# A change to a kernel

A Trainium2 kernel in Tile for eight cores. Each change is traced through the code before it is run; then its result is given, and at the end why.

## The inputs

From the reference program:

~~~python
kernel_name = 'mk_macaron_d1_jaxref_r4_64ac9c'
~~~

The reference program's inputs, by name, type and shape, before any split over the cores:

~~~text
L0_attn_x: bfloat16 [8, 512, 512]
L0_attn_Wq: bfloat16 [512, 512]
L0_attn_Wk: bfloat16 [512, 512]
L0_attn_Wv: bfloat16 [512, 512]
L0_attn_Wo: bfloat16 [512, 512]
L0_ffn_w_gate_up: bfloat16 [4096, 512]
L0_ffn_w_proj: bfloat16 [512, 2048]
~~~

## The kernel

This version passes the check below.

~~~python
from concourse import mybir
import concourse.bass as bass
from concourse.libnrt import PhysicalAddress, get_dma_mask_from_physical, logical_to_physical_core_id
AX = ("core_a", "core_b", "hbm")
GROUPS = [list(range(8))]
def input_shard_spec():
    return {
        "L0_attn_x": (AX, None, None),
        "L0_ffn_w_gate_up": (AX, None),
        "L0_ffn_w_proj": (None, AX),
    }
def kernel(tc, ins, outs):
    nc = tc.nc
    bf, f32, u16 = mybir.dt.bfloat16, mybir.dt.float32, mybir.dt.uint16
    A, AF, X = mybir.AluOpType, mybir.ActivationFunctionType, mybir.AxisListType.X
    out = outs[0]
    from contextlib import ExitStack
    with ExitStack() as st:
        cp = st.enter_context(tc.sbuf_pool(name="cp", bufs=1))
        wk = st.enter_context(tc.sbuf_pool(name="wk", bufs=2))
        zp = st.enter_context(tc.sbuf_pool(name="zp", bufs=8))
        pp_ = st.enter_context(tc.sbuf_pool(name="pp", bufs=4))
        hp_ = st.enter_context(tc.sbuf_pool(name="hp", bufs=3))
        mm = st.enter_context(tc.psum_pool(name="mm", bufs=3))
        at = st.enter_context(tc.psum_pool(name="at", bufs=2))
        tpp = st.enter_context(tc.psum_pool(name="tpp", bufs=1))
        sst = ExitStack()
        sp = sst.enter_context(tc.sbuf_pool(name="sp", bufs=1))
        wnp = sst.enter_context(tc.sbuf_pool(name="wnp", bufs=2))
        wgu = sp.tile([128, 4, 512], bf, name="wgu")
        gsrc = ins["L0_ffn_w_gate_up"].rearrange("(a p) d -> p a d", p=128)
        xt = cp.tile([128, 4, 512], bf, name="xt")
        xsrc = ins["L0_attn_x"][0].rearrange("(a p) d -> p a d", p=128)
        wpj = sp.tile([128, 4, 256], bf, name="wpj")
        nc.sync.dma_start(out=wgu[:, 0, :], in_=gsrc[:, 0, :])
        nc.scalar.dma_start(out=xt[:, 0:2, :], in_=xsrc[:, 0:2, :])
        nc.sync.dma_start(out=wgu[:, 1:4, :], in_=gsrc[:, 1:4, :])
        nc.scalar.dma_start(out=wpj[:], in_=ins["L0_ffn_w_proj"].rearrange("(a p) h -> p a h", p=128))
        nc.sync.dma_start(out=xt[:, 2:4, :], in_=xsrc[:, 2:4, :])
        ident = cp.tile([128, 128], bf, name="ident")
        nc.gpsimd.memset(ident[:], 1.0)
        nc.gpsimd.affine_select(out=ident[:], in_=ident[:], pattern=[[1, 128]], compare_op=A.is_equal, fill=0.0, base=0, channel_multiplier=-1)
        mhalf = cp.tile([128, 1], f32, name="mhalf")
        nc.gpsimd.memset(mhalf[:], -0.5)
        ones = cp.tile([128, 1], bf, name="ones")
        nc.gpsimd.memset(ones[:], 1.0)
        smask = cp.tile([128, 256], f32, name="smask")
        nc.gpsimd.memset(smask[:], 0.0)
        nc.gpsimd.affine_select(out=smask[:], in_=smask[:], pattern=[[1, 256]], compare_op=A.is_ge, fill=1e30, base=0, channel_multiplier=-1)
        nc.gpsimd.affine_select(out=smask[:], in_=smask[:], pattern=[[-1, 256]], compare_op=A.is_ge, fill=1e30, base=128, channel_multiplier=1)
        col = cp.tile([128, 2], f32, name="col")
        nc.gpsimd.memset(col[:], -0.25)
        for r in range(4):
            nc.gpsimd.memset(col[32 * r : 32 * r + 16, 1:2], 0.0)
        nc.gpsimd.tensor_scalar(col[:, 0:1], col[:, 1:2], -1.0, -0.25, A.mult, A.add)
        qsel = (col[:, 0:1], col[:, 1:2])
        guw = [cp.tile([128, 8, 4, 128], bf, name=f"guw{p}") for p in range(4)]
        wpw = [cp.tile([128, 8, 512], bf, name=f"wpw{p}") for p in range(2)]
        mine = [sp.tile([128, 512], bf, name=f"mine{p}") for p in range(6)]
        def quant(w4, wq):
            def v(x):
                return x.rearrange("p (a g) e -> p a g e", a=4)
            def bc(x):
                return x.rearrange("p (a g) -> p a g", a=4).unsqueeze(3).to_broadcast([128, 4, 2, 64])
            s = wnp.tile([128, 8], f32, name="q_s")
            nc.vector.tensor_reduce(s[:].rearrange("p (a g) -> p a g", a=4), w4, X, A.add, apply_absolute_value=True)
            ab = wnp.tile([128, 8, 64], bf, name="q_ab")
            nc.vector.tensor_scalar(v(ab[:].bitcast(u16)), w4.bitcast(u16), 0x7FFF, None, A.bitwise_and)
            sc = wnp.tile([128, 8], bf, name="q_sc")
            nc.vector.tensor_scalar(sc[:], s[:], 1.0 / 64, 1e-8, A.mult, A.max)
            th = wnp.tile([128, 8], bf, name="q_th")
            nc.vector.tensor_scalar(th[:], sc[:], 0.5, None, A.mult)
            yield
            sg = wnp.tile([128, 8, 64], bf, name="q_sg")
            nc.vector.scalar_tensor_tensor(v(sg[:].bitcast(u16)), w4.bitcast(u16), 0x8000, bc(sc[:].bitcast(u16)), A.bitwise_and, A.bitwise_or)
            yield
            nc.vector.tensor_tensor(v(ab[:]), v(ab[:]), bc(th[:]), A.is_gt)
            nc.vector.tensor_tensor(wq[:], ab[:], sg[:], A.mult)
            yield
        wT = {}
        wn = {}
        def wd(n, behind=True):
            wT[n] = cp.tile([128, 4, 512], bf, name="t" + n)
            wn[n] = wnp.tile([128, 4, 512], bf, name="n" + n, tag="wn")
            if behind:
                nc.gpsimd.memset(wn[n][:, 0, 0:1], 0.0)
            nc.sync.dma_start(out=wn[n][:], in_=ins["L0_attn_" + n].rearrange("(a p) d -> p a d", p=128))
        def wt(n, a):
            tp = at.tile([128, 4, 128], bf, name="tpw", tag="S")
            for k in range(4):
                nc.tensor.transpose(tp[:, k, :], wn[n][:, a, k * 128 : k * 128 + 128], ident[:])
            nc.scalar.copy(wT[n][:, :, a * 128 : a * 128 + 128], tp[:])
        cst = ExitStack()
        cc = cst.enter_context(tc.collective(replica_groups=GROUPS, shared_outs=[g[:] for g in guw] + [w[:] for w in wpw], sems=6))
        def ln_stats(src):
            stt = wk.tile([128, nc.vector.BN_STATS_DIM], f32, name="ln_s")
            nc.vector.bn_stats(stt[:], src)
            mv = wk.tile([128, 2], f32, name="ln_mv")
            nc.vector.bn_aggr(mv[:], stt[:])
            rs = wk.tile([128, 1], f32, name="ln_r")
            nc.gpsimd.tensor_scalar(rs[:], mv[:, 1:2], 1e-5, None, A.add)
            nc.gpsimd.tensor_tensor(rs[:], rs[:], mhalf[:], A.pow)
            return mv, rs
        def ln_norm(src, tag="ln_x", stats=None):
            mv, rs = stats or ln_stats(src)
            xn = wk.tile([128, 512], bf, name="ln_x", tag=tag)
            eng = nc.vector if stats else nc.gpsimd
            eng.tensor_scalar(xn[:], src, mv[:, 0:1], rs[:], A.subtract, A.mult)
            return xn
        def ln_T(xn, dst):
            tp = mm.tile([128, 4, 128], bf, name="tpl", tag="mm")
            for k in range(4):
                nc.tensor.transpose(tp[:, k, :], xn[:, k * 128 : k * 128 + 128], ident[:])
            with tc.high_priority(offset=200):
                nc.scalar.copy(dst[:], tp[:])
        xnT = [cp.tile([128, 4, 128], bf, name=f"xnT{q}") for q in range(4)]
        xaT = [cp.tile([128, 4, 128], bf, name=f"xaT{q}") for q in range(4)]
        xbT = [cp.tile([128, 4, 128], bf, name=f"xbT{q}") for q in range(4)]
        wqs = {}
        def quantise(p):
            wqs[p] = wnp.tile([128, 8, 64], bf, name="q_w")
            w = wgu[:, p, :] if p < 4 else wpj[:, :, (p - 4) * 128 : (p - 3) * 128]
            yield from quant(w.rearrange("p (a g e) -> p a g e", e=64, a=4) if p < 4 else w.rearrange("p a (g e) -> p a g e", e=64), wqs[p])
        def ship(p):
            tp = tpp.tile([128, 4, 128], bf, name="tp", tag="tp")
            wqf = wqs[p][:].rearrange("p g e -> p (g e)")
            for k in range(4):
                nc.tensor.transpose(tp[:, k, :], wqf[:, k * 128 : k * 128 + 128], ident[:])
            nc.scalar.copy(mine[p][:].rearrange("p (k h) -> p k h", k=4), tp[:])
            dst = guw[p][:].rearrange("p r k h -> p r (k h)") if p < 4 else wpw[p - 4][:]
            cc.remote_dma_broadcast_einops(dst, mine[p][:], remote_sem=cc.sems[p], repeat="R p f -> S p R f")
        def arrived(p):
            cc.wait_inc(cc.sems[p], 16, acquire=[guw[p][:] if p < 4 else wpw[p - 4][:]])
        x1 = cp.tile([128, 4, 512], f32, name="x1")
        y = cp.tile([128, 4, 512], bf, name="y")
        Q = [[cp.tile([128, 4, 128], bf, name=f"Q{v}{q}") for q in range(4)] for v in range(2)]
        K = [cp.tile([128, 4, 128], bf, name=f"K{q}") for q in range(4)]
        V = [cp.tile([128, 32, 17], bf, name=f"V{q}") for q in range(4)]
        for q in range(4):
            nc.gpsimd.memset(V[q][:, :, 16:17], 1.0)
        deferred = []
        def defer(n, fn):
            deferred.append([n, fn])
        def tick():
            for d in list(deferred):
                d[0] -= 1
                if d[0] <= 0:
                    deferred.remove(d)
                    d[1]()
        def ffn(q, xT, res, dst, nxt, silu=False):
            eps = (4 if silu else 16) * 1.1920929e-07
            h = hp_.tile([128, 16, 128], bf, name="h")
            sq = hp_.tile([128, 16, 128], bf, name="sq")
            for p in range(4):
                for c in (0, 2):
                    ps = mm.tile([128, 4, 128], f32, name="ps_gu", tag="mm")
                    for i, slot in enumerate((c, c + 1, c + 4, c + 5)):
                        for k in range(4):
                            nc.tensor.matmul(ps[:, i, :], guw[p][:, slot, k, :], xT[:, k, :], start=k == 0, stop=k == 3)
                    hs = slice(4 * p + c, 4 * p + c + 2)
                    g = wk.tile([128, 2, 128], f32, name="g")
                    with tc.high_priority(offset=200):
                        if silu:
                            nc.scalar.activation(g[:], ps[:, 0:2, :], AF.Silu)
                        else:
                            th = wk.tile([128, 2, 128], f32, name="th")
                            nc.scalar.activation(th[:], ps[:, 0:2, :], AF.Tanh, scale=0.5)
                            nc.vector.scalar_tensor_tensor(g[:], th[:], 1.0, ps[:, 0:2, :], A.add, A.mult)
                        nc.vector.tensor_tensor(h[:, hs, :], ps[:, 2:4, :], g[:], A.mult)
                    nc.gpsimd.tensor_tensor(sq[:, hs, :], h[:, hs, :], h[:, hs, :], A.mult)
                    yield
            iv = wk.tile([128, 1], f32, name="iv")
            if nxt is None and q == 3:
                ss = mm.tile([128, 1], f32, name="ss", tag="mm")
                for half in range(2):
                    ds = slice(half * 256, half * 256 + 256)
                    ps = mm.tile([128, 256], f32, name="ps_dn", tag="mm")
                    for i in range(16):
                        j = 2 * (i % 8) + i // 8
                        nc.tensor.matmul(ps[:], h[:, 4 * (j % 4) + j // 4, :], wpw[i // 8][:, i % 8, ds], start=i == 0, stop=i == 15)
                    if half == 0:
                        for j in range(16):
                            nc.tensor.matmul(ss[:], sq[:, j, :], ones[:], start=j == 0, stop=j == 15)
                        nc.vector.tensor_scalar(iv[:], ss[:], 1.0 / 512, eps, A.mult, A.add)
                        nc.gpsimd.tensor_tensor(iv[:], iv[:], mhalf[:], A.pow)
                    nc.vector.scalar_tensor_tensor(dst[:, q, ds], ps[:], iv[:], res[:, q, ds], A.mult, A.add)
                    yield
                send(3)
                send(4)
                return
            ps = mm.tile([128, 512], f32, name="ps_dn", tag="mm")
            for i in range(16):
                j = 2 * (i % 8) + i // 8
                nc.tensor.matmul(ps[:], h[:, 4 * (j % 4) + j // 4, :], wpw[i // 8][:, i % 8, :], start=i == 0, stop=i == 15)
                if i == 11:
                    ss = mm.tile([128, 1], f32, name="ss", tag="mm")
                    for j in range(16):
                        nc.tensor.matmul(ss[:], sq[:, j, :], ones[:], start=j == 0, stop=j == 15)
                    nc.vector.tensor_scalar(iv[:], ss[:], 1.0 / 512, eps, A.mult, A.add)
                    nc.gpsimd.tensor_tensor(iv[:], iv[:], mhalf[:], A.pow)
                if i % 4 == 3 and i < 15:
                    yield
            nc.vector.scalar_tensor_tensor(dst[:, q, :], ps[:], iv[:], res[:, q, :], A.mult, A.add)
            if nxt is None:
                defer(1, lambda: send(q))
            if nxt is not None:
                xn = ln_norm(dst[:, q, :])
                defer(5, lambda: ln_T(xn, nxt))
            yield
        def chain():
            yield from ffn(2, xnT[2], xt, x1, xaT[2])
            yield from ffn(3, xnT[3], xt, x1, xaT[3])
            for q in range(4):
                yield from ffn(q, xbT[q], x1, y, None)
        fgen = chain()
        def F(n=1):
            for _ in range(n):
                next(fgen, None)
                tick()
        def kq(q, n):
            ps = mm.tile([128, 4, 128], f32, name="ps_qk", tag="mm")
            for t in range(4):
                for k in range(4):
                    nc.tensor.matmul(ps[:, t, :], wT[n][:, k, t * 128 : t * 128 + 128], xaT[q][:, k, :], start=k == 0, stop=k == 3)
            with tc.high_priority(offset=200):
                if n == "Wk":
                    nc.scalar.copy(K[q][:], ps[:])
                else:
                    nc.vector.tensor_scalar(Q[0][q][:], ps[:], qsel[0], None, A.mult)
                    nc.scalar.activation(Q[1][q][:], ps[:], AF.Copy, scale=qsel[1])
        def vv(q):
            ps = mm.tile([128, 512], f32, name="ps_v", tag="mm")
            for k in range(4):
                nc.tensor.matmul(ps[:], xaT[q][:, k, :], wT["Wv"][:, k, :], start=k == 0, stop=k == 3)
            with tc.high_priority(offset=200):
                nc.scalar.copy(V[q][:, :, 0:16], ps[:].rearrange("p (h d) -> p h d", d=16))
        P, PT, ao, nm, S = {}, {}, {}, {}, {}
        def kbs(q):
            return [q - 1, q] if q else [0]
        def scores(q, t):
            if t == 0:
                nm[q] = wk.tile([128, 32], f32, name="nm")
                ao[q] = wk.tile([128, 512], bf, name="ao")
            for i in range(2):
                S[i] = at.tile([128, 4, 256], f32, name=f"S{i}", tag="S")
            for v in range(2):
                for i, kb in enumerate(kbs(q)):
                    for r in range(4):
                        rs = slice(32 * r, 32 * r + 32)
                        nc.tensor.matmul(S[r // 2][:, 2 * (r % 2) + v, i * 128 : i * 128 + 128], Q[v][q][rs, t, :], K[kb][rs, t, :], start=True, stop=True, tile_position=(32 * r, 0))
        def softmax(q, t, hp):
            W = 128 * len(kbs(q))
            P[q, t, hp] = pp_.tile([128, 4, 256], bf, name="P")
            for hh in range(4):
                h = 8 * t + 4 * hp + hh
                m = nm[q][:, h : h + 1]
                Z = zp.tile([128, 256], f32, name="Z")
                nc.vector.tensor_tensor_reduce(
                    out=Z[:, 0:W], in0=S[hp][:, hh, 0:W], in1=smask[:, 256 - W : 256],
                    scale=1.0, scalar=3e38, op0=A.add, op1=A.min, accum_out=m,
                )
                nc.scalar.activation(P[q, t, hp][:, hh, 0:W], Z[:, 0:W], AF.Exp, bias=m, scale=-1.0)
        def trans(q, t, hp):
            nk = len(kbs(q))
            pt = tpp.tile([128, 8, 128], bf, name="pt", tag="tp")
            for hh in range(4):
                for i in range(nk):
                    nc.tensor.transpose(pt[:, hh * nk + i, :], P[q, t, hp][:, hh, i * 128 : i * 128 + 128], ident[:])
            PT[q, t, hp] = pp_.tile([128, 8, 128], bf, name="PT")
            eng = nc.vector.tensor_copy if hp == 0 or nk == 1 else nc.scalar.copy
            with tc.high_priority(offset=200):
                eng(PT[q, t, hp][:, 0 : 4 * nk, :], pt[:, 0 : 4 * nk, :])
        def values(q, t):
            nk = len(kbs(q))
            pv = mm.tile([128, 8, 17], f32, name="pv", tag="mm")
            for h8 in range(8):
                for i, kb in enumerate(kbs(q)):
                    nc.tensor.matmul(pv[:, h8, :], PT[q, t, h8 // 4][:, h8 % 4 * nk + i, :], V[kb][:, 8 * t + h8, :], start=i == 0, stop=i == nk - 1)
            with tc.high_priority(offset=200):
                rc = wk.tile([128, 8], f32, name="rc")
                nc.vector.reciprocal(rc[:], pv[:, :, 16])
                nc.vector.tensor_tensor(
                    ao[q][:, t * 128 : t * 128 + 128].rearrange("p (h d) -> p h d", d=16), pv[:, :, 0:16], rc[:].unsqueeze(2).to_broadcast([128, 8, 16]), A.mult
                )
        aT = {}
        def out_a(q):
            tp = mm.tile([128, 4, 128], bf, name="tpl", tag="mm")
            for k in range(4):
                nc.tensor.transpose(tp[:, k, :], ao[q][:, k * 128 : k * 128 + 128], ident[:])
            aT[q] = wk.tile([128, 4, 128], bf, name="aT")
            with tc.high_priority(offset=200):
                nc.scalar.copy(aT[q][:], tp[:])
        def out_b(q):
            ps = mm.tile([128, 512], f32, name="ps_o", tag="mm")
            for k in range(4):
                nc.tensor.matmul(ps[:], aT[q][:, k, :], wT["Wo"][:, k, :], start=k == 0, stop=k == 3)
            nc.vector.tensor_tensor(x1[:, q, :], ps[:], x1[:, q, :], A.add)
            xn = ln_norm(x1[:, q, :], "ln_xb")
            defer(4, lambda: ln_T(xn, xbT[q]))
        f0 = ffn(0, xnT[0], xt, x1, xaT[0], silu=True)
        f1 = ffn(1, xnT[1], xt, x1, xaT[1], silu=True)
        order = iter((f0, f0, f1, f1) * 4)
        def u(n=1):
            for _ in range(n):
                next(next(order))
        def run(g):
            for _ in g:
                pass
        with tc.manual_schedule(engines={mybir.EngineType.PE, mybir.EngineType.Pool, mybir.EngineType.DVE, mybir.EngineType.Activation}):
            wd("Wq", False)
            run(quantise(0))
            lst = [ln_stats(xt[:, 0, :]), ln_stats(xt[:, 1, :])]
            ship(0)
            wd("Wk")
            for q in range(2):
                ln_T(ln_norm(xt[:, q, :], stats=lst[q]), xnT[q])
            for i in range(4):
                wt("Wq", i)
            run(quantise(1))
            ship(1)
            run(quantise(2))
            arrived(0)
            u(2)
            ship(2)
            g3, g4, g5 = quantise(3), quantise(4), quantise(5)
            next(g3)
            u()
            next(g3)
            u()
            next(g3)
            next(g4)
            arrived(1)
            u()
            wt("Wk", 0)
            next(g4)
            u()
            ship(3)
            next(g4)
            next(g5)
            u()
            wt("Wk", 1)
            next(g5)
            u()
            ship(4)
            next(g5)
            arrived(2)
            u()
            wt("Wk", 2)
            u()
            ship(5)
            wd("Wv")
            wd("Wo")
            lst = [ln_stats(xt[:, 2, :])]
            u()
            wt("Wk", 3)
            lst.append(ln_stats(xt[:, 3, :]))
            u()
            n2 = ln_norm(xt[:, 2, :], stats=lst[0])
            arrived(3)
            u()
            n3 = ln_norm(xt[:, 3, :], stats=lst[1])
            ln_T(n2, xnT[2])
            u()
            ln_T(n3, xnT[3])
            arrived(4)
            u()
            arrived(5)
            u()
        cst.close()
        with tc.manual_schedule(engines={mybir.EngineType.PE}):
            todo = [("Wv", i) for i in range(4)] + [("Wo", i) for i in range(4)]
            for f in (f0, f1):
                for _ in f:
                    tick()
                    if todo:
                        wt(*todo.pop(0))
            for w in todo:
                wt(*w)
        sst.close()
        evp = st.enter_context(tc.sbuf_pool(name="ev", bufs=1))
        rv = [evp.tile([128, 8, 512], bf, name=f"rv{i}") for i in range(3)] + [evp.tile([128, 8, 256], bf, name=f"rv{i}") for i in range(3, 5)]
        osrc = out.rearrange("b (a p) d -> p b a d", p=128)
        c2 = st.enter_context(tc.collective(replica_groups=GROUPS, shared_outs=[e[:] for e in rv], sems=5))
        pid = nc.sync.partition_id()
        def send(i):
            q, ds = (i, slice(0, 512)) if i < 3 else (3, slice((i - 3) * 256, (i - 2) * 256))
            src = y[:, q, ds]
            for arm in tc.SwitchCoreId([mybir.EngineType.Pool], n=256):
                lg = arm.logical
                r = lg % 8
                if r == 0:
                    if i == 0:
                        c2.wait_entry_barrier(synchronizes=[rv[0][:]])
                    inc = 0
                    for k in range(1, 8):
                        m = get_dma_mask_from_physical(logical_to_physical_core_id(lg - r + k, arm.node_id_4, trn_type="TRN2"), int(arm) % 128)
                        inc += bin(m).count("1")
                    c2.wait_inc(c2.sems[i], inc, acquire=[rv[i][:]])
                else:
                    dst = logical_to_physical_core_id(lg - r, arm.node_id_4, trn_type="TRN2")
                    pa = PhysicalAddress.from_phys(dst, node_id=arm.node_id_4)
                    m = get_dma_mask_from_physical(int(arm) % 128, dst)
                    c2.remote_dma(rv[i][:, r, :], src, remote_sem=c2.sems[i], pid=pa.pnc, routing_id=pa.rid, dma_engine_mask=m)
            with tc.If(pid == 0):
                nc.sync.dma_start(out=osrc[:, 1:8, q, ds], in_=rv[i][:, 1:8, :])
                nc.sync.dma_start(out=osrc[:, 0, q, ds], in_=src)
        with tc.manual_schedule(engines={mybir.EngineType.PE}):
            F(2)
            kq(0, "Wk")
            F()
            kq(0, "Wq")
            vv(0)
            F()
            qt = [(q, t) for q in range(4) for t in range(4)]
            for i in range(18):
                cur = qt[i] if i < 16 else None
                p1 = qt[i - 1] if 1 <= i < 17 else None
                p2 = qt[i - 2] if i >= 2 else None
                if cur:
                    scores(*cur)
                    softmax(*cur, 0)
                F()
                if cur:
                    softmax(*cur, 1)
                if p2:
                    values(*p2)
                if p1:
                    trans(*p1, 0)
                if cur and cur[0] < 3 and cur[1] >= 2:
                    kq(cur[0] + 1, "Wk" if cur[1] == 2 else "Wq")
                F()
                if p2 and p2[1] == 3:
                    out_a(p2[0])
                    F()
                if p1:
                    trans(*p1, 1)
                if p2 and p2[1] == 3:
                    out_b(p2[0])
                if cur and cur[0] < 3 and cur[1] == 2:
                    vv(cur[0] + 1)
                elif cur and cur[0] > 0:
                    F()
            F(100)
~~~

## The check

Each version is built for the chip and then run in the instruction-level simulator with its race detector on. The run must end, and the outputs must be finite and agree with the reference within bounds. A version can fail by a data race, a semaphore race, a deadlock, NaN or inf, wrong values, a read of memory that it has not written, or a refusal by the build. The simulator fills memory that was never written with NaN and refuses most reads of bytes that still belong to an earlier tile. Tile gives a tile its slot at its first write; tiles of one tag take their slots in the order in which the code first writes them, while other ready work may be reordered; a deadlock over slots is found when the kernel is built. The race detector takes semaphore waits and drains, with what follows from them, as order. Queue order serves between TensorE's matmuls and transposes, except in the row-tile case below; on another engine it does not order a compute instruction's write after an earlier compute instruction's read, whatever the distance. It also counts as data races, when nothing orders them, two engines on one PSUM bank and 32-partition quadrant, reads included; two matmuls from different row tiles of one tiling mode into one bank and quadrant; and two Pool instructions in which different Q7 cores both read or both write the same 16 partitions, the cores being counted from each operand's start partition. A wait on an engine's compute instruction covers its earlier compute instructions. Most reads of SBUF or PSUM bytes last written under another tensor's name are refused, padding included.

## Change 1, to the kernel above

~~~diff
--- before.py
+++ after.py
@@ -207,10 +207,13 @@
                 xn = ln_norm(dst[:, q, :])
                 defer(5, lambda: ln_T(xn, nxt))
             yield
+        ready = set()
         def chain():
             yield from ffn(2, xnT[2], xt, x1, xaT[2])
             yield from ffn(3, xnT[3], xt, x1, xaT[3])
             for q in range(4):
+                while q not in ready:
+                    yield
                 yield from ffn(q, xbT[q], x1, y, None)
         fgen = chain()
         def F(n=1):
@@ -296,7 +299,7 @@
                 nc.tensor.matmul(ps[:], aT[q][:, k, :], wT["Wo"][:, k, :], start=k == 0, stop=k == 3)
             nc.vector.tensor_tensor(x1[:, q, :], ps[:], x1[:, q, :], A.add)
             xn = ln_norm(x1[:, q, :], "ln_xb")
-            defer(4, lambda: ln_T(xn, xbT[q]))
+            defer(4, lambda: (ln_T(xn, xbT[q]), ready.add(q)))
         f0 = ffn(0, xnT[0], xt, x1, xaT[0], silu=True)
         f1 = ffn(1, xnT[1], xt, x1, xaT[1], silu=True)
         order = iter((f0, f0, f1, f1) * 4)
@@ -427,7 +430,7 @@
                 if p1:
                     trans(*p1, 0)
                 if cur and cur[0] < 3 and cur[1] >= 2:
-                    kq(cur[0] + 1, "Wk" if cur[1] == 2 else "Wq")
+                    kq(cur[0] + 1, "Wq" if cur[1] == 2 else "Wk")
                 F()
                 if p2 and p2[1] == 3:
                     out_a(p2[0])
@@ -438,6 +441,6 @@
                     out_b(p2[0])
                 if cur and cur[0] < 3 and cur[1] == 2:
                     vv(cur[0] + 1)
-                elif cur and cur[0] > 0:
+                elif cur:
                     F()
             F(100)
~~~

### Trace

1. Hunks in order.
 - Hunk 1 adds the Python set `ready`. In `chain()` it adds `while q not in ready: yield` before each second-FFN `ffn(q, xbT[q], x1, y, None)`. This touches the emission order of reads of `xbT[q]` and of `mm`, `h` and `sq` tiles.
 - Hunk 2 makes the deferred call in `out_b` run `ln_T(xn, xbT[q])` and then `ready.add(q)`.
 - Hunk 3 swaps the projections: `Wq` at t=2 and `Wk` at t=3, touching `Q[0/1][q+1]`, `K[q+1]` and `mm`.
 - Hunk 4 turns `elif cur and cur[0] > 0` into `elif cur`, which adds one `F()` at i=0, 1 and 3.

2. Yield counts. A non-silu `ffn` yields 4×2=8 times in the gate loop, then at i=3, 7, 11, then once at the end: 12. The last one (`nxt is None and q == 3`) yields 8+2=10. So F1–F12 are ffn 2 and F13–F24 are ffn 3.

3. F numbering after the change. Before the loop: F1–F4. i=0: 5–7; i=1: 8–10; i=2: 11–12; i=3: 13–15; i=4: 16–18; i=5: 19–22, with `out_b(0)` after F21. i=6: 23–24; i=7: 25–27; i=8: 28–30; i=9: 31–34, with `out_b(1)` after F33.

4. Does ffn(0) now read `xbT[0]` before it is written? `defer(4, ...)` made after F21 counts down at F22, 23, 24 and 25, so `ln_T` is emitted in F25's `tick()`. `next(fgen)` runs before that tick. At F25 an ungated chain would have emitted matmuls on unwritten `xbT[0]`. Here 0 is not in `ready`, so F25 only yields; its tick emits the copy and adds 0. F26 starts ffn(0). The line `while q not in ready` closes this.

5. Later gates. ffn(0) takes F26–F37. `out_b(1)` after F33 gives `xbT[1]` at F37, and ffn(1) starts at F38. i=10: 35–36; i=11: 37–39; i=12: 40–42; i=13: 43–46, with `out_b(2)` after F45, so `xbT[2]` comes at F49. ffn(1) takes F38–F49, and ffn(2) starts at F50. i=14: 47–49; i=15: 50–52; i=16: 53–54; i=17: 55–57, then `out_b(3)`. `F(100)` covers F58–F157; `xbT[3]` comes at F61, as ffn(2) ends, and ffn(3) takes F62–F71. No gate spins forever, and all of y is produced. The closure binds each call's own q.

6. Is `xaT` ready for the moved projections? f0's last yield defers 5; its own tick and f1's four ticks emit `xaT[0]` before the loop. f1's deferral has 4 left and fires at F4. `kq(1)` and `vv(1)` at i=2 are later. `xaT[2]` is deferred at F12 and fires at F16 (i=4), before `kq(2)` at i=6. `xaT[3]` is deferred at F24 and fires at F28 (i=8), before i=10. All writers precede.

7. Does `scores(1,0)` at i=4 find K? With the swap, `kq(1,"Wk")` is at i=3, before i=4. `scores(q)` reads only `K[q-1]`, `K[q]` and `Q[v][q]`; the same holds at i=7→8 and i=11→12. K[0] and Q[0] are written before the loop. `wT` was filled earlier under the same names. The swap closes.

8. Could PSUM slots lock? `mm` has 3 slots. ffn 2 holds `ps_dn` from F9 to F12, now over i=1 to i=2. In between come `pv` and `ps_qk`, each read out by the lines following its matmuls; at i==11 `ss` joins `ps_dn`, leaving one free. The earlier spacing held `ps_dn` across `pv`, `ps_qk` and `ps_v` too, more than three tiles, so slots come from a free pool rather than strict rotation. PE code order is itself a valid serial order, with at most two long-lived tiles at once.

9. SBUF tags. `ln_x` holds one xn from F12 to F16, the next from F24 to F28; `ln_xb` holds one over four ticks; both have 2 slots. `aT`, `ao`, `P` and `PT` keep their order. In `chain()`, `h` and `sq` are used by one ffn at a time with 3 slots.

10. `x1` order: ffn writes `x1[:, 2]` at F12 and `x1[:, 3]` at F24; `out_b(2)` and `out_b(3)` come after F45 and F57. ffn(0) reads `x1[:, 0]` after `out_b(0)`. No semaphores are hand-written here; Tile orders these accesses and shared banks.

11. Sends: `send(0)` fires at F37, `send(1)` at F49, `send(2)` at F61, then 3 and 4 inside ffn(3). Each runs once, in the same order on every core, so the `c2.sems[i]` counts and entry barrier are untouched.

12. The riskiest access is the `xbT[0]` read at F26, one tick behind its write; `ready.add(q)` after `ln_T` together with the gate closes it. Nothing found leads to a failure, so the forecast is a pass, with some residue for slot scheduling.

Verdict before the run: it passes the check (chance of passing: 90 in 100).

### Result

The version passed the check.

## Why change 1 passed

A near version read memory that it had not written, or went out of bounds:

~~~text
concourse.bass_interp.WorkerFailure: Worker process crashed during simulation: 1 (exit code 1), 2 (exit code 1), 3 (exit code 1), 4 (exit code 1), 5 (exit code 1), 6 (exit code 1), 7 (exit code 1), 8 (exit code 1)
Worker 1 raised RuntimeError: Attempt to read data for sbuf tensor xbT0_177 (id: 34) accessed memory that's uninitialized
(The other workers' errors are in this exception's `raised`, and on stderr.)
~~~

From that version to this one:

~~~diff
--- before.py
+++ after.py
@@ -208,8 +208,11 @@
                 defer(5, lambda: ln_T(xn, nxt))
             yield
+        ready = set()
         def chain():
             yield from ffn(2, xnT[2], xt, x1, xaT[2])
             yield from ffn(3, xnT[3], xt, x1, xaT[3])
             for q in range(4):
+                while q not in ready:
+                    yield
                 yield from ffn(q, xbT[q], x1, y, None)
         fgen = chain()
@@ -297,5 +300,5 @@
             nc.vector.tensor_tensor(x1[:, q, :], ps[:], x1[:, q, :], A.add)
             xn = ln_norm(x1[:, q, :], "ln_xb")
-            defer(4, lambda: ln_T(xn, xbT[q]))
+            defer(4, lambda: (ln_T(xn, xbT[q]), ready.add(q)))
         f0 = ffn(0, xnT[0], xt, x1, xaT[0], silu=True)
         f1 = ffn(1, xnT[1], xt, x1, xaT[1], silu=True)
~~~

The danger lies in the three `F()` calls that `elif cur:` adds at i=0, 1 and 3. Each advances `fgen` ahead of the attention. `chain()` always finishes its two 12-yield calls for q=2 and q=3 at F24. In the old spacing `out_b(0)` followed F18, so its deferred `ln_T` ran in F22. Now it follows F21, and `defer(4, ...)` runs in F25's `tick()`. `F` calls `next(fgen, None)` before `tick()`, so an ungated F25 traces matmuls on `xbT[0]` before the code that writes it.

The near version has the extra calls without the gate, and its message names `xbT0_177` as uninitialized; that the reader is the first matmul of `ffn(0, ...)` is likely.

`while q not in ready: yield` spends F25 idle, and `ready.add(q)` follows `ln_T`, so `ffn(0)` starts at F26. The one-step shift also aligns the rest: `xbT[1]`, `xbT[2]` and `xbT[3]` appear at F37, F49 and F61, and their readers start at F38, F50 and F62. The rule comes from the code and the message: a read must be traced after its write. Tile builds dependencies from traced accesses and does not move a later-traced write ahead of an earlier read.

On a chip. No chip run of this version is shown, and a pass in the simulator leaves that open.

The trace in hindsight. Step 4 decided it: it found that F25 would read unwritten `xbT[0]` if ungated, which is the near version's message, and closed it by the gate. Recounting gives the same values: `out_b` after F21, F33, F45 and F57, and readers at F26, F38, F50 and F62. The yields of 12 and 10 and the `xaT` writes at F4, F16 and F28 also agree. 

Step 8 rested partly on inference about slots; the pass settles that this build found no deadlock over `mm`. It also bears out step 5's statement that no gate spins forever: by the count the last sends run at F72, well before F157.

To carry over. When extra steps are given to a generator interleaved with deferred work, count for each consumer the step at which its input's write is traced, including whether the generator advances before or after the deferred calls run. A readiness flag closes the gap if it is set after the write is traced and the remaining steps suffice to finish.
